# A change to a kernel

A Trainium2 kernel in raw Bass. Each change is traced through the code before it is run; then its result is given, and at the end why.

## The inputs

The reference program's inputs, by name, type and shape:

~~~text
x: float32 [128, 64, 128]
adj: float32 [64, 64]
L0_gnn_Wg0: float32 [128, 128]
L0_gnn_bg0: float32 [128]
L0_gnn_Wg1: float32 [128, 128]
L0_gnn_bg1: float32 [128]
L0_gnn_Wih: float32 [4, 512, 128]
L0_gnn_Whh: float32 [4, 512, 128]
L0_gnn_bih: float32 [4, 512]
L0_gnn_bhh: float32 [4, 512]
L0_ffn_router_w: float32 [32, 128]
L0_ffn_router_b: float32 [32]
L0_ffn_W1: float32 [32, 128, 32]
L0_ffn_b1: float32 [32, 32]
L0_ffn_W2: float32 [32, 32, 128]
L0_ffn_b2: float32 [32, 128]
L1_gnn_W1: float32 [128, 128]
L1_gnn_b1: float32 [128]
L1_gnn_W2: float32 [128, 128]
L1_gnn_b2: float32 [128]
L1_ffn_Wg: float32 [128, 8]
L1_ffn_bg: float32 [8]
L1_ffn_W1: float32 [8, 128, 512]
L1_ffn_b1: float32 [8, 512]
L1_ffn_W2: float32 [8, 512, 128]
L1_ffn_b2: float32 [8, 128]
~~~

## The kernel

This version passes the check below. Parts that the changes do not touch are left out, as marked.

~~~python
from contextlib import ExitStack
import concourse.bass as bass
from concourse import mybir
F32 = mybir.dt.float32
BF16 = mybir.dt.bfloat16
F32R = mybir.dt.float32r
I32 = mybir.dt.int32
ALU = mybir.AluOpType
ACT = mybir.ActivationFunctionType
AX = mybir.AxisListType
P = 128
D = 128
NODES = 64
BATCH = 128
TOK = BATCH * NODES
TILE = 512
NT = TOK // TILE
RING = 4
LAG = 3
GROUP = 4
SKIPS = 4
AFTER = 3
# ... lines 23 to 26 left out
EPS = 1e-5
SHIFTS = 24
BESIDE_LSTM = (5, 5, 4, 4)
BESIDE_FFN = ((2, 8),)
LEAF = 16
BIG = 2.0 ** 100
HALF_EXPONENT = float(0x1fbd1df5)
class Chain:
    def __init__(self, engine, sem):
        self.engine, self.sem, self.n = engine, sem, 0
    def made(self, ins):
        self.n += 1
        ins.then_inc(self.sem, 1)
        return self.n
    def wait(self, n):
        self.engine.wait_ge(self.sem, n)
    def __call__(self, ins):
        self.wait(self.made(ins))
    def restart(self):
        self.engine.sem_clear(self.sem)
        self.n = 0
def build(nc, xT, adj, adjT, wg, bg0, bg1, wihT, whhT, bih, bhh, rwT, rb, f0w1, f0b1, f0w2, f0b2,
          g1w, g1b1, g1b2, wgate, bgate, f1w1, f1b1, f1w2, f1b2, outT):
    with ExitStack() as ctx:
        def sb(name, shape, dt=F32):
            return ctx.enter_context(nc.sbuf_tensor(name, shape, dt))
        def sem(name):
            return ctx.enter_context(nc.semaphore(name))
        X = sb("X", [P, TOK])
        with ExitStack() as first:
            Hh, WL, W11, W21, W10, W20 = (first.enter_context(nc.sbuf_tensor(name, shape, F32)) for name, shape in (
                ("Hh", [P, TOK]),
                ("WL", [P, 2, SKIPS, 4, D]),
                ("W11", [P, E1, H1]), ("W21", [P, E1, C1, D]),
                ("W10", [P, C0, P]), ("W20", [P, C0, D])))
        W11H, W21H = sb("W11H", [P, E1, H1], F32R), sb("W21H", [P, E1, C1, D], F32R)
        W11L = sb("W11L", [P, E1, H1], F32R)
        NXH, NXL = sb("NXH", [P, GROUP, TILE], F32R), sb("NXL", [P, GROUP, TILE], F32R)
        HIDH, HIDL = sb("HIDH", [P, RING, TILE], F32R), sb("HIDL", [P, RING, TILE], F32R)
        W21L = sb("W21L", [P, E1, C1, D], F32R)
        WG = sb("WG", [P, 2, D])
        BG = sb("BG", [P, 2, D])
        WIH, WHH = WL[:, 0], WL[:, 1]
        BL = sb("BL", [P, 2, SKIPS, 4])
        RW = sb("RW", [P, E0])
        RB = sb("RB", [P, E0])
# ... lines 73 to 77 left out
        WGATE = sb("WGATE", [P, E1])
        BGATE = sb("BGATE", [P, E1])
# ... lines 80 to 92 left out
        MIX_A = sb("MIX_A", [P, P])
        MIX_U = sb("MIX_U", [P, P])
        MIX_UT = sb("MIX_UT", [P, P])
        CX = sb("CX", [P, GROUP, TILE])
        SQ = sb("SQ", [P, GROUP, TILE])
        RS = sb("RS", [P, GROUP, TILE])
        NX = sb("NX", [P, GROUP, TILE])
        PS = ctx.enter_context(nc.psum_tensor("PS", [P, 8, TILE], F32))
        LG = sb("LG", [P, GROUP * 4, E0])
# ... lines 102 to 104 left out
        RSTD = sb("RSTD", [P, GROUP * 4])
        OHT = RS[0:E0, :, :]
# ... lines 107 to 111 left out
        WB, PR = SQ[:, 0:2, :], SQ[:, 2:4, :]
        BLS = sb("BLS", [P, SKIPS, 4])
        GT = (CX, SQ)
        CC, TC, HS = RS[:, 0:2, :], RS[:, 2:4, :], NX[:, 0:2, :]
        bl_sum = sem("bl_sum")
        ld_adj, ld_x, ld_g, ld_w = sem("ld_adj"), sem("ld_x"), sem("ld_g"), sem("ld_w")
        ADJ = sb("ADJ", [NODES, NODES])
        ADJT = sb("ADJT", [NODES, NODES])
        mix_zero = sem("mix_zero")
        WLOADS = [
# ... lines 122 to 128 left out
        GLOADS = [(WG[:, :, :], wg), (BG[:, 0, :], bg0.partition_broadcast(P)), (BG[:, 1, :], bg1.partition_broadcast(P))]
        N_LOADS = len(WLOADS)
        G_LOADS = len(GLOADS) + 2
        QB = sb("QB", [P, NODES])
        YQ = sb("YQ", [NODES, 1])
        YB = sb("YB", [P, 1])
        QT = sb("QT", [NODES, NODES])
        sc = sb("sc", [P, 24])
        VC = sb("VC", [NODES, 4])
        ROW = sb("ROW", [P, NODES])
        OFF = sb("OFF", [P, NODES + 1])
        RSQ = sb("RSQ", [P, NODES])
        NE2 = sb("NE2", [P, 2, NODES])
        TMP = sb("TMP", [NODES, 2, NODES])
        HALF = NODES // 2
        CF = sb("CF", [P, 2, HALF])
        SCRATCH = sb("SCRATCH", [P, 15 * 3 * NODES])
        XB = SCRATCH[:, 0:HALF * SHIFTS].rearrange("p (i k) -> p i k", k=SHIFTS)
        GER = SCRATCH[:, HALF * SHIFTS:HALF * SHIFTS + 2 * NODES].rearrange("p (a b) -> p a b", a=2)
        STEPS0, STEPS1 = (SCRATCH[0:NODES, 1024 + 64 * k:1088 + 64 * k].rearrange("p (i a c) -> p i a c", a=2, c=2)
                          for k in range(2))
        TERMS = SCRATCH[0:NODES, 1152:1152 + 8 * LEAF].rearrange("p (c i a b) -> p c i a b", c=2, a=2, b=2)
        LAM = sb("LAM", [P, SHIFTS])
        REC = sb("REC", [P, SHIFTS])
        CNT = sb("CNT", [P, SHIFTS])
        ZZ = sb("ZZ", [NODES, 2, NODES])
        V6 = sb("V6", [NODES, 3, 2])
        AE = sb("AE", [NODES, 3])
        SC3 = sb("SC3", [NODES, 3, 3])
        lf = sb("lf", [NODES, 42, LEAF + 1])
        UU = sb("UU", [NODES, 2, NODES])
# ... lines 160 to 165 left out
        S = {}
        LN = "mean cent sq var sd rec spread norm "
# ... lines 168 to 173 left out
        L = {(p, n): sem(f"lstm{p}_{n}") for p in range(1, SKIPS + 1) for n in ("gate", "act", "fc", "ig", "c", "tc", "h")}
        stored = sem("stored")
        block = ctx.enter_context(nc.Block())
        def tok(t, n=TILE):
            return bass.ds(t * TILE, n)
        def plan(p):
            windows = NODES // p
            batches = {1: 8, 2: 16, 3: 16, 4: 32}[p]
            return windows, batches, BATCH // batches // 2
        BLOCK = 32
        def window(p, i, u, t):
            windows, batches, _ = plan(p)
            if p == 1:
                return Hh[:, bass.ds((i * 2 + u) * TILE, TILE)].rearrange("q (w b) -> q w b", b=batches)
            block, first = (i * 2 + u, 0) if batches == BLOCK else (i, u * batches)
            view = Hh[:, bass.ds(block * (BLOCK * NODES), BLOCK * NODES)].rearrange("q (n b) -> q n b", b=BLOCK)
            return view[:, t:t + (windows - 1) * p + 1:p, first:first + batches]
        def wide(x, p):
            windows, batches, _ = plan(p)
            return x[:, 0:windows * batches].rearrange("q (w b) -> q w b", b=batches)
        def by_batch(i, u):
            view = Hh[:, bass.ds(i * (BLOCK * NODES), BLOCK * NODES)].rearrange("q (n b) -> q b n", b=BLOCK)
            return view[:, u * (TILE // NODES):(u + 1) * (TILE // NODES), :]
        def batches_of(x):
            return x.rearrange("q (b n) -> q b n", n=NODES)
        GATES = (0, 2, 1, 3)
        def first_step(t):
            return 1 + 7 * t // 2
        def tiles_at(i, after):
            return [t for t in range(NT) if i - first_step(t) == after]
        assert first_step(NT - 1) + 7 <= NODES - 3
        @block.sync
        def _(sp):
            sp.dma_start(ADJ[:, :], adj).then_inc(ld_adj, 16)
            sp.dma_start(ADJT[:, :], adjT).then_inc(ld_adj, 16)
            for k in range(4):
                sp.dma_start(X[:, k * TOK // 4:(k + 1) * TOK // 4], xT[:, k * TOK // 4:(k + 1) * TOK // 4])\
                  .then_inc(ld_x, 16)
            for dst, src in GLOADS:
                sp.dma_start(dst, src).then_inc(ld_g, 16)
            sp.wait_ge(mix_zero, 1)
            for r in range(2):
                blk = slice(r * NODES, (r + 1) * NODES)
                sp.dma_start(MIX_A[blk, blk], adjT).then_inc(ld_g, 16)
            for dst, src in WLOADS:
                sp.dma_start(dst, src).then_inc(ld_w, 16)
            sp.wait_ge(mixes_ready, 1)
            for m, (mix, u) in enumerate(((MIX_U, 0), (MIX_UT, 1))):
                for r in range(2):
                    blk = slice(r * NODES, (r + 1) * NODES)
                    sp.dma_start(mix[blk, blk], UU[:, u, :]).then_inc(mixes_ready, 16)
            with sp.Fori(0, NT) as t:
                sp.wait_ge(S["f1", "out"], t + 1)
                sp.dma_start(outT[:, tok(t)], X[:, tok(t)]).then_inc(stored, 16)
            sp.wait_ge(stored, 16 * NT)
        @block.gpsimd
        def _(pool):
            g = nc.gpsimd
            ch = Chain(pool, adj_chain)
            g.memset(ident[:, :], 0.0)
            g.memset(ones[:, :], 1.0)
            g.memset(mean_w[:, :], 1.0 / D)
            g.memset(eps_c[:, 0:1], EPS)
            g.memset(eps_c[:, 1:2], 1e-30)
            ch(g.memset(MIX_A[:, :], 0.0))
            ch(g.affine_select(out=ident[:, :], in_=ident[:, :], compare_op=ALU.not_equal, fill=1.0, base=0,
                               pattern=[[-1, P]], channel_multiplier=1))
            g.drain().then_inc(consts, 1)
            g.nop().then_inc(mix_zero, 1)
            g.memset(ident_b[:, :], 0.0)
            g.memset(neg_sel[:, :, :], -BIG)
            g.memset(sel1[:, :, :, :], 1.0)
            g.memset(GW3[:, :, :, :], 0.0)
            g.iota(iota_e[:, :], [[1, E0]], base=-64, channel_multiplier=0, allow_small_or_imprecise_dtypes=True)
            g.iota(iota_k[:, :], [[1, SHIFTS]], base=1, channel_multiplier=0, allow_small_or_imprecise_dtypes=True)
            g.iota(iota_p[:, :], [[1, 1]], base=0, channel_multiplier=1, allow_small_or_imprecise_dtypes=True)
            g.memset(MIX_U[:, :], 0.0)
            ch(g.memset(MIX_UT[:, :], 0.0))
            g.affine_select(out=ident_b[:, :], in_=ident_b[:, :], compare_op=ALU.not_equal, fill=1.0, base=0,
                            pattern=[[-1, P]], channel_multiplier=1)
            ch(g.affine_select(out=neg_sel[:, :, :], in_=neg_sel[:, :, :], compare_op=ALU.is_ge, fill=0.0, base=0,
                               pattern=[[P, C0], [1, P]], channel_multiplier=-H0))
            ch(g.affine_select(out=neg_sel[:, :, :], in_=neg_sel[:, :, :], compare_op=ALU.is_gt, fill=0.0, base=H0,
                               pattern=[[-P, C0], [-1, P]], channel_multiplier=H0))
            for u in range(GROUP):
                ch(g.affine_select(out=sel1[:, u, :, :], in_=sel1[:, u, :, :], compare_op=ALU.is_ge, fill=0.0,
                                   base=-32 * u, pattern=[[-3, E1], [0, P]], channel_multiplier=1))
                ch(g.affine_select(out=sel1[:, u, :, :], in_=sel1[:, u, :, :], compare_op=ALU.is_gt, fill=0.0,
                                   base=32 * u + 3, pattern=[[3, E1], [0, P]], channel_multiplier=-1))
            g.drain().then_inc(consts, 1)
            pool.wait_ge(L[SKIPS, "h"], 2 + 2 * SKIPS * plan(SKIPS)[2])
            with pool.Fori(0, NT // GROUP) as i:
                for u in range(GROUP):
                    x = batches_of(X[:, tok(i * GROUP + u)])
                    g.tensor_tensor(x, x, by_batch(i, u), ALU.add).then_inc(S["f0", "res"], 1)
            with pool.Fori(0, NT // GROUP) as i:
                for u in range(GROUP):
                    pool.wait_ge(S["f0", "norm"], i * GROUP + u + 1)
                    g.tensor_copy(Hh[:, tok(i * GROUP + u)], NX[:, u, :]).then_inc(S["f0", "kept"], 1)
            g.nop().then_inc(S["f0", "room"], GROUP)
            with pool.Fori(0, NT // GROUP) as i:
                for u in range(GROUP):
                    t = i * GROUP + u
                    pool.wait_ge(S["f0", "relu"], i * GROUP + u + 1)
                    g.tensor_tensor(X[:, tok(t)], X[:, tok(t)], SQ[:, u, :], ALU.add).then_inc(S["f0", "room"], 1)
            pool.wait_ge(S["f0", "room"], GROUP + NT)
            g.nop().then_inc(S["f0", "out"], 1)
            for k, (w, high, low) in enumerate(((W11[:, :, :], W11H[:, :, :], W11L[:, :, :]),
                                                (W21[:, :, :, :], W21H[:, :, :, :], W21L[:, :, :, :]))):
                g.tensor_copy(high, w).then_inc(S["f1", "split"], 1)
                pool.wait_ge(S["f1", "split"], 2 * k + 1)
                g.tensor_tensor(low, w, high.bitcast(F32), ALU.subtract).then_inc(S["f1", "split"], 1)
        @block.vector
        def _(dve):
            v = nc.vector
            ch = Chain(dve, eig_v)
            dve.wait_ge(consts, 1)
            dve.wait_ge(ld_adj, 32)
            pe_n = [0]
            act_n = [0]
            def ask_pe(ins):
                pe_n[0] += 1
                ins.then_inc(eig_req, 1)
                dve.wait_ge(eig_pe, pe_n[0])
            def ask(ins):
                pe_n[0] += 1
                ins.then_inc(eig_req, 1)
            def root_twice(ins, x, out, tmp, step=None):
                act_n[0] += 1
                ins.then_inc(eig_sq, 1)
                if step is not None:
                    gnn_beside_root(step)
                dve.wait_ge(eig_act, act_n[0])
                ch(v.reciprocal(tmp, out))
                ch(v.scalar_tensor_tensor(out, tmp, x, out, ALU.mult, ALU.add))
            def blocks(x):
                return x.rearrange("p (q d) -> p q d", q=TILE // P)
            def row_bias(row):
                return row.unsqueeze(1).to_broadcast([P, TILE // P, D])
            def done(n, t):
                dve.wait_ge(S["g0", n], t + 1)
            def gnn_beside_row(step):
                if step == 0:
                    dve.wait_ge(ld_x, 64)
                    dve.wait_ge(ld_g, 16 * G_LOADS)
                for t in tiles_at(step, 1):
                    done("mean", t)
                    v.tensor_tensor(CX[:, t % 4, :], X[:, tok(t)], PS[:, 2, :], ALU.subtract).then_inc(S["g0", "cent"], 1)
                for t in tiles_at(step, 6):
                    done("y2", t)
                    v.tensor_tensor(blocks(SQ[:, t % 4, :]), blocks(PS[:, 6, :]), row_bias(BG[:, 1, :]), ALU.add)\
                     .then_inc(S["g0", "y2s"], 1)
                for t in tiles_at(step, 3):
                    done("sd", t)
                    cols = slice(4 * (t % 4), 4 * (t % 4) + 4)
                    v.reciprocal(RSTD[:, cols], RSTD[:, cols]).then_inc(S["g0", "rec"], 1)
            def gnn_beside_root(step):
                for t in tiles_at(step, 3):
                    done("rec", t)
                    done("y1", t)
                    for q in range(TILE // P):
                        last = v.scalar_tensor_tensor(SQ[:, t % 4, q * P:(q + 1) * P], PS[:, 4, q * P:(q + 1) * P],
                                                      RSTD[:, 4 * (t % 4) + q:4 * (t % 4) + q + 1], BG[:, 0, :],
                                                      ALU.mult, ALU.add)
                    last.then_inc(S["g0", "y1s"], 1)
            LOW, UP = slice(0, NODES), slice(NODES, P)
            def s(k):
                return sc[LOW, k:k + 1]
            def both(k):
                return sc[:, k:k + 1]
            def absolute(out, x):
                return v.scalar_tensor_tensor(out, x, -1.0, x, ALU.mult, ALU.max)
# ... lines 346 to 365 left out
            def lrow(k, a=0, b=LEAF):
                return lf[:, k, a:b]
            def one(k):
                return lf[:, k, 0:1]
# ... lines 370 to 398 left out
                def after(n):
                    yield
                    lc.wait(n)
# ... lines 402 to 525 left out
            DR, ER, EP = ROW[LOW, :], OFF[LOW, 1:], OFF[LOW, 0:NODES]
# ... lines 527 to 564 left out
                joint = st.made(v.scalar_tensor_tensor(XB[UP, HALF - 1, :], REC[UP, :], NE2[UP, 0, HALF:HALF + 1],
                                                       XB[UP, HALF - 1, :], ALU.mult, ALU.add))
                yield
                st.wait(joint)
                negative = st.made(v.tensor_scalar(XB, XB, 0.0, None, ALU.is_lt))
                yield
                st.wait(negative)
                counted = st.made(v.tensor_reduce(CNT[:, :], XB.rearrange("p i k -> p k i"), AX.X, ALU.add))
                yield
                st.wait(counted)
                moved = st.made(v.tensor_scalar(REC[LOW, :], CNT[UP, :], -1.0, None, ALU.mult))
                yield
                st.wait(moved)
                flagged = st.made(v.scalar_tensor_tensor(CNT[LOW, :], CNT[LOW, :], iota_p[:, 0:1], REC[LOW, :],
                                                         ALU.subtract, ALU.is_le))
                yield
                st.wait(flagged)
                place = st.made(v.tensor_reduce(s(4), CNT[LOW, :], AX.X, ALU.add))
                yield
                st.wait(place)
                st(v.scalar_tensor_tensor(s(2), s(4), s(3), s(2), ALU.mult, ALU.add))
                st(v.tensor_scalar(s(3), s(3), 1.0 / (SHIFTS + 1), None, ALU.mult))
                st(v.tensor_copy(sc[UP, 2:4], sc[LOW, 2:4]))
            def bisect_and_sweep(passes, sweeps):
                with dve.Fori(0, passes):
                    st = Chain(dve, sturm_v)
                    lc = Chain(dve, leaf_v)
                    st.restart()
                    lc.restart()
                    counting = halves(st)
                    def sturm_step():
                        next(counting, None)
                    for _ in leaf_sweeps(lc, sweeps):
                        sturm_step()
                    for _ in counting:
                        pass
            def at(st, n, g, u=0, per=1):
                dve.wait_ge(S[st, n], g * (GROUP * per) + u + 1)
            def centre(st, g):
                for u in range(GROUP):
                    at(st, "mean", g, u)
                    v.tensor_tensor(CX[:, u, :], X[:, tok(g * GROUP + u)], PS[:, u, :], ALU.subtract)\
                     .then_inc(S[st, "cent"], 1)
            def normalise(st, g):
                dve.wait_ge(S[st, "sd"], g + 1)
                v.reciprocal(RSTD[:, :], RSTD[:, :]).then_inc(S[st, "rec"], 1)
                for u in range(GROUP):
                    at(st, "spread", g, u)
                    v.tensor_tensor(NX[:, u, :], CX[:, u, :], PS[:, 4 + u, :], ALU.mult).then_inc(S[st, "norm"], 1)
            dve.wait_ge(ld_w, 16 * N_LOADS)
            v.tensor_tensor(BLS[:, :, :], BL[:, 0, :, :], BL[:, 1, :, :], ALU.add).then_inc(bl_sum, 1)
            def passes_beside_lstm():
                st = Chain(dve, sturm_v)
                lc = Chain(dve, leaf_v)
                for sweeps in BESIDE_LSTM:
                    counting = halves(st)
                    for _ in leaf_sweeps(lc, sweeps):
                        next(counting, None)
                        yield
                    for _ in counting:
                        yield
            eigenvalues = passes_beside_lstm()
            def beside_lstm(pieces):
                for _ in range(pieces):
                    next(eigenvalues, None)
            for p in range(1, SKIPS + 1):
                windows, batches, pairs = plan(p)
                cols = windows * batches
                v.nop().then_inc(L[p, "h"], 2)
                for i in range(pairs):
                    for t in range(p):
                        pieces = 3 if t == 0 else 7 if p == 3 else 10
                        for u in range(2):
                            n = i * (2 * p) + (2 * t + u)
                            gate = lambda k: GT[u][:, k, 0:cols]
                            c, tc = CC[:, u, 0:cols], TC[:, u, 0:cols]
                            beside_lstm(pieces)
                            dve.wait_ge(L[p, "act"], n + 3)
                            if t == 0:
                                v.tensor_tensor(c, gate(0), gate(2), ALU.mult).then_inc(L[p, "c"], 1)
                            else:
                                v.tensor_tensor(c, c, gate(1), ALU.mult).then_inc(L[p, "fc"], 1)
                                v.tensor_tensor(gate(0), gate(0), gate(2), ALU.mult).then_inc(L[p, "fc"], 1)
                                dve.wait_ge(L[p, "fc"], i * (4 * (p - 1)) + 4 * (t - 1) + 2 * u + 2)
                                v.tensor_tensor(c, c, gate(0), ALU.add).then_inc(L[p, "c"], 1)
                        for u in range(2):
                            n = i * (2 * p) + (2 * t + u)
                            beside_lstm(pieces)
                            dve.wait_ge(L[p, "tc"], n + 1)
                            h = window(p, i, u, p - 1) if t == p - 1 else wide(HS[:, u, :], p)
                            v.tensor_tensor(h, wide(GT[u][:, 3, :], p), wide(TC[:, u, :], p), ALU.mult)\
                             .then_inc(L[p, "h"], 1)
            for _ in eigenvalues:
                pass
            def first_of(eq, one, width, peak, source, small):
                iota = iota_e[:, 0:width].unsqueeze(1).to_broadcast([P, GROUP * 4, width])
                def spread(x):
                    return x.unsqueeze(2).to_broadcast([P, GROUP * 4, width])
                small(v.tensor_reduce(M16[:, peak, :], source, AX.X, ALU.max))
                small(v.tensor_tensor(eq, source, spread(M16[:, peak, :]), ALU.is_ge))
                small(v.tensor_tensor(eq, eq, iota, ALU.mult))
                small(v.tensor_reduce(M16[:, 5, :], eq, AX.X, ALU.min))
                small(v.tensor_tensor(one, spread(M16[:, 5, :]), iota, ALU.is_equal))
            dve.wait_ge(L[SKIPS, "h"], 2 + 2 * SKIPS * plan(SKIPS)[2])
            def inverse(g):
                dve.wait_ge(S["f0", "sd"], g + 1)
                v.reciprocal(RSTD[:, :], RSTD[:, :]).then_inc(S["f0", "rec"], 1)
            def logits(g):
                for u in range(GROUP):
                    at("f0", "spread", g, u)
                    v.tensor_tensor(NX[:, u, :], CX[:, u, :], PS[:, 4 + u, :], ALU.mult).then_inc(S["f0", "norm"], 1)
                dve.wait_ge(S["f0", "lg"], g + 1)
                v.tensor_tensor(LG[:, :, :], PS[:, 4, :].rearrange("p (b e) -> p b e", e=E0),
                                RB[:, :].unsqueeze(1).to_broadcast([P, GROUP * 4, E0]), ALU.add)\
                 .then_inc(S["f0", "lgs"], 1)
            def choice(g):
                dve.wait_ge(S["f0", "lgs"], g + 1)
                first_of(EQ0[:, :, :], ONE0[:, :, :], E0, 0, LG[:, :, :], Chain(dve, S["f0", "small"]))
                v.nop().then_inc(S["f0", "oh"], 1)
            centre("f0", 0)
            inverse(0)
            with dve.Fori(0, NT // GROUP - 1) as g:
                dve.sem_clear(S["f0", "small"])
                logits(g)
                centre("f0", g + 1)
                choice(g)
                inverse(g + 1)
                dve.wait_ge(S["f0", "kept"], g * GROUP + GROUP)
            dve.sem_clear(S["f0", "small"])
            logits(NT // GROUP - 1)
            choice(NT // GROUP - 1)
            dve.wait_ge(S["f0", "kept"], NT)
            for passes, sweeps in BESIDE_FFN:
                bisect_and_sweep(passes, sweeps)
            lam = s(17)
            ch(v.tensor_scalar(s(5), s(3), (SHIFTS + 1) / 2.0, None, ALU.mult))
            ch(v.tensor_tensor(lam, s(2), s(5), ALU.add))
# ... lines 702 to 707 left out
            CUTS = slice(LEAF - 1, 3 * LEAF, LEAF)
            BELOW = slice(LEAF, 3 * LEAF + 1, LEAF)
            def three(k, per=1):
                return SCRATCH[LOW, k * 3 * NODES:(k + per) * 3 * NODES].rearrange("p (m j) -> p m j", m=3)
            D3, E3, P3, NE3, QQ, RR = three(0), three(1), three(2), three(3, 2), three(5, 2), three(7, 2)
            GM, EQ, CD, CU, ZD, ZU = (three(k) for k in range(9, 15))
# ... lines 714 to 736 left out
            def ends(t, i):
                return t[:, :, i:2 * NODES - i:last - 2 * i]
# ... lines 739 to 776 left out
            def cut(c, torn, sign, live):
                ch(v.tensor_scalar(s(6), ER[:, c:c + 1], 0.0, 0.5, ALU.is_ge, ALU.subtract))
                ch(v.tensor_scalar(s(6), s(6), 2.0, None, ALU.mult))
                ch(v.scalar_tensor_tensor(s(7), ZD[:, 0, c + 1:c + 2], s(6), ZD[:, 0, c:c + 1], ALU.mult, ALU.add))
                ch(v.tensor_scalar(sign, s(7), 0.0, 0.5, ALU.is_lt, ALU.subtract))
                ch(absolute(ZU[:, 0, 0:2], ZD[:, torn, c:c + 2]))
                ch(v.tensor_reduce(s(7), ZU[:, 0, 0:2], AX.X, ALU.max))
                ch(v.tensor_tensor(s(7), s(7), ER[:, c:c + 1], ALU.mult))
                ch(absolute(s(7), s(7)))
                ch(v.tensor_tensor(live, s(7), s(18), ALU.is_gt))
# ... lines 787 to 793 left out
            def choose(out, a, b, flag):
                ch(v.tensor_tensor(s(2), a, b, ALU.subtract))
                ch(v.scalar_tensor_tensor(out, s(2), flag, b, ALU.mult, ALU.add))
# ... lines 797 to 806 left out
            dve.wait_ge(S["f0", "out"], 1)
            with dve.Fori(0, NT // GROUP) as g:
                centre("g1", g)
                normalise("g1", g)
# ... lines 811 to 826 left out
            def spread(x):
                return x.unsqueeze(2).to_broadcast([P, GROUP * 4, E1])
            def by_tile(x):
                return x.rearrange("p (u q) e -> p u q e", u=GROUP)
            def part(k):
                return GW3[:, :, :, k:3 * E1:3].rearrange("p q u e -> p u q e")
            GATE = (
# ... lines 834 to 848 left out
            DEVIATION = (
# ... lines 850 to 858 left out
            WEIGHTS = (
# ... lines 860 to 902 left out
                if k == 95:
                    v.tensor_copy(part(2), by_tile(rest)).then_inc(S["f1", "w3"], 1)
                if k == CHUNKS - C1:
                    dve.wait_ge(S["f1", "wT"], n + 1)
                    v.tensor_copy(WT3[:, :], PS[:, 3, :]).then_inc(S["f1", "wTs"], 1)
            CHUNKS = GROUP * E1 * C1
            def main(g, n):
                for k in range(CHUNKS + LAG):
                    if k < CHUNKS:
                        at("f1", "act", g, k, E1 * C1)
                        v.tensor_tensor(HIDL[:, k % RING, :], NX[:, k % RING, :], HIDH[:, k % RING, :].bitcast(F32),
                                        ALU.subtract).then_inc(S["f1", "low"], 1)
                    ke = (k - LAG) // C1
                    if k >= LAG and (k - LAG) % C1 == C1 - 1:
                        u, e = ke // E1, ke % E1
                        at("f1", "used", g, ke * C1 + C1 - 1, E1 * C1)
                        at("f1", "wbs", g, ke, E1)
                        v.scalar_tensor_tensor(PR[:, e % 2, :], PS[:, 6 + e % 2, :], B21[:, e:e + 1], WB[:, e % 2, :],
                                               ALU.add, ALU.mult).then_inc(S["f1", "prod"], 1)
                        at("f1", "prod", g, ke + 2, E1)
                        last = v.tensor_tensor(X[:, tok(g * GROUP + u)], X[:, tok(g * GROUP + u)], PR[:, e % 2, :], ALU.add)
                        if e == E1 - 1:
                            last.then_inc(S["f1", "out"], 1)
                    if n is not None:
                        prepare(k, n)
            dve.wait_ge(S["g1", "out"], NT)
            dve.wait_ge(S["f1", "split"], 4)
            v.nop().then_inc(S["f1", "prod"], 2)
            for k in range(CHUNKS + 2):
                prepare(k, 0, (3, 4, 5, 6))
            with dve.Fori(0, NT // GROUP - 1) as g:
                main(g, g + 1)
            main(NT // GROUP - 1, None)
        @block.scalar
        def _(act):
            a = nc.scalar.activation
            for n in range(1 + NODES - 2):
                act.wait_ge(eig_sq, n + 1)
                x, out = (sc[0:NODES, 3:4], sc[0:NODES, 4:5]) if n == 0 else (sc[:, 8:9], sc[:, 9:10])
                a(out, x, ACT.Sqrt, bias=eps_c[0:NODES if n == 0 else P, 1:2]).then_inc(eig_act, 1)
                for t in tiles_at(n - 1, 7):
                    act.wait_ge(S["g0", "m2"], t + 1)
                    a(by_batch(t // GROUP, t % GROUP), batches_of(PS[:, 7, :]), ACT.Relu).then_inc(S["g0", "out"], 1)
                for t in tiles_at(n - 1, 4):
                    act.wait_ge(S["g0", "m1"], t + 1)
                    a(RS[:, t % 4, :], PS[:, 5, :], ACT.Relu).then_inc(S["g0", "g"], 1)
                for t in tiles_at(n - 1, 1):
                    act.wait_ge(S["g0", "cent"], t + 1)
                    a(SQ[:, t % 4, :], CX[:, t % 4, :], ACT.Square).then_inc(S["g0", "sq"], 1)
                for t in tiles_at(n - 1, 2):
                    act.wait_ge(S["g0", "var"], t + 1)
                    a(RSTD[:, 4 * (t % 4):4 * (t % 4) + 4], PS[:, 2, 0:4], ACT.Sqrt, bias=eps_c[:, 0:1])\
                        .then_inc(S["g0", "sd"], 1)
            def at(st, n, g, u=0, per=1):
                act.wait_ge(S[st, n], g * (GROUP * per) + u + 1)
            def squares(st, g):
                for u in range(GROUP):
                    at(st, "cent", g, u)
                    a(SQ[:, u, :], CX[:, u, :], ACT.Square).then_inc(S[st, "sq"], 1)
            def deviations(st, g):
                at(st, "var", g, GROUP - 1)
                a(RSTD[:, :], PS[:, 4, 0:GROUP * 4], ACT.Sqrt, bias=eps_c[:, 0:1]).then_inc(S[st, "sd"], 1)
            act.wait_ge(bl_sum, 1)
            a(warm[:, :], eps_c[:, 0:1], ACT.Sigmoid)
            for p in range(1, SKIPS + 1):
                windows, batches, pairs = plan(p)
                cols = windows * batches
                if p > 1:
                    act.wait_ge(L[p - 1, "h"], 2 + 2 * (p - 1) * plan(p - 1)[2])
                nc.scalar.nop().then_inc(L[p, "act"], 2)
                with act.Fori(0, pairs) as i:
                    for t in range(p):
                        for u in range(2):
                            n = i * (2 * p) + (2 * t + u)
                            act.wait_ge(L[p, "h"], n + 1)
                            for m, k in enumerate(GATES):
                                if k == 1 and t == 0:
                                    continue
                                per = i * (2 * (4 * p - 1)) + ((0 if t == 0 else 6 + 8 * (t - 1)) + u * (3 if t == 0 else 4))
                                act.wait_ge(L[p, "gate"], per + (m + 1 if t or m < 2 else m))
                                last = a(GT[u][:, k, 0:cols], PS[:, 4 * u + k, 0:cols], ACT.Tanh if k == 2 else ACT.Sigmoid,
                                         bias=BLS[:, p - 1, k:k + 1])
                            last.then_inc(L[p, "act"], 1)
                        for u in range(2):
                            n = i * (2 * p) + (2 * t + u)
                            act.wait_ge(L[p, "c"], n + 1)
                            a(TC[:, u, 0:cols], CC[:, u, 0:cols], ACT.Tanh).then_inc(L[p, "tc"], 1)
            a(warm[:, :], eps_c[:, 0:1], ACT.Sqrt)
            def statistics(g):
                squares("f0", g)
                at("f0", "var", g, GROUP - 1)
                a(RSTD[:, :], PS[:, 0, 0:GROUP * 4], ACT.Sqrt, bias=eps_c[:, 0:1]).then_inc(S["f0", "sd"], 1)
            def flags(g):
                for u in range(GROUP):
                    at("f0", "ohT", g, u)
                    a(NOT0[:, tok(g * GROUP + u)], PS[0:E0, 4 + u, :], ACT.Copy, scale=-1.0, bias=1.0)\
                        .then_inc(S["f0", "nots"], 1)
            statistics(0)
            with act.Fori(0, NT // GROUP - 1) as g:
                statistics(g + 1)
                flags(g)
            flags(NT // GROUP - 1)
            nc.scalar.nop().then_inc(S["f0", "bank"], GROUP)
            act.wait_ge(S["f0", "nots"], NT)
            with act.Fori(0, NT // GROUP) as g:
                for u in range(GROUP):
                    a(OHT[:, u, :], NOT0[:, tok(g * GROUP + u)], ACT.Copy, scale=-1.0, bias=1.0)\
                        .then_inc(S["f0", "flags"], 1)
                for k in range(GROUP * C0 + AFTER):
                    if k < GROUP * C0:
                        at("f0", "hid", g, k, C0)
                        if k >= 4:
                            at("f0", "o", g, k - 4, C0)
                        a(CX[:, k % 4, :], PS[:, k % 4, :], ACT.Relu, bias=B10[:, k % C0:k % C0 + 1])\
                            .then_inc(S["f0", "act"], 1)
                    if k >= C0 + AFTER - 1 and (k - AFTER + 1) % C0 == 0:
                        u = (k - AFTER + 1) // C0 - 1
                        at("f0", "fin", g, u)
                        at("f0", "room", g, u)
                        a(SQ[:, u, :], PS[:, 4 + u, :], ACT.Relu).then_inc(S["f0", "relu"], 1)
                        at("f0", "relu", g, u)
                        nc.scalar.nop().then_inc(S["f0", "bank"], 1)
            with act.Fori(0, NT // GROUP) as g:
                squares("g1", g)
                deviations("g1", g)
                for u in range(GROUP):
                    at("g1", "m1", g, u)
                    a(RS[:, u, :], PS[:, 4 + u, :], ACT.Relu, bias=G1B1[:, 0:1]).then_inc(S["g1", "g"], 1)
            CHUNKS = GROUP * E1 * C1
            def prepare(k, n, banks=(3, 3, 3, 3)):
                for u in range(GROUP):
                    if k == 11 * u + 2:
                        at("f1", "cent", n, u)
                        a(RS[:, u, :], CX[:, u, :], ACT.Square).then_inc(S["f1", "sq"], 1)
                    if k == 11 * u + 6:
                        at("f1", "var", n, u)
                        a(RSTD[:, 4 * u:4 * u + 4], PS[:, banks[u], 0:4], ACT.Copy).then_inc(S["f1", "vars"], 1)
# ... lines 1040 to 1061 left out
            for k in range(CHUNKS + 1):
                prepare(k, 0, (3, 4, 5, 6))
            with act.Fori(0, NT // GROUP - 1) as g:
                main(g, g + 1)
            main(NT // GROUP - 1, None)
        @block.tensor
        def _(pe):
# ... lines 1069 to 1072 left out
            def asked():
                requests[0] += 1
                pe.wait_ge(eig_req, requests[0])
            def variance(out, squares):
                for q in range(TILE // P):
                    last = mm(out[:, q:q + 1], squares[:, q * P:(q + 1) * P], mean_w[:, 0:1], start=True, stop=True)
                return last
            def spread(out, u):
                for q in range(TILE // P):
                    b = 4 * u + q
                    last = mm(out[:, q * P:(q + 1) * P], RSTD[:, b:b + 1].broadcast_to([P, P]), ident[:, :],
                              start=True, stop=True)
                return last
            def used(n, t):
                if t:
                    pe.wait_ge(S["g0", n], t)
            def made(n, t):
                pe.wait_ge(S["g0", n], t + 1)
            def by_blocks(bank, src, weight, t, n):
                for q in range(TILE // P):
                    last = mm(PS[:, bank, q * P:(q + 1) * P], src[:, t % 4, q * P:(q + 1) * P], weight, start=True, stop=True)
                last.then_inc(S["g0", n], 1)
            def gnn_after_row(step):
                for t in tiles_at(step, 6):
                    made("y2s", t)
                    used("out", t)
                    by_blocks(7, SQ, MIX_A[:, :], t, "m2")
                for t in tiles_at(step, 5):
                    made("g", t)
                    used("y2s", t)
                    by_blocks(6, RS, WG[:, 1, :], t, "y2")
                for t in tiles_at(step, 0):
                    used("sd", t)
                    mm(PS[:, 2, :], mean_w[:, :], X[:, tok(t)], start=True, stop=True).then_inc(S["g0", "mean"], 1)
                for t in tiles_at(step, 2):
                    used("y1s", t)
                    by_blocks(4, CX, WG[:, 0, :], t, "y1")
                    made("sq", t)
                    variance(PS[:, 2, 0:4], SQ[:, t % 4, :]).then_inc(S["g0", "var"], 1)
                for t in tiles_at(step, 3):
                    made("y1s", t)
                    used("g", t)
                    by_blocks(5, SQ, MIX_A[:, :], t, "m1")
            asked()
            mm(PS[0:NODES, 0, 0:NODES], ones[0:NODES, 0:NODES], TMP[:, 1, :], start=True, stop=True).then_inc(eig_pe, 1)
            for i in range(NODES):
                asked()
                mm(PS[:, 0, i:NODES], YQ[:, 0:1].broadcast_to([NODES, P]), QB[0:NODES, i:], start=True, stop=True)\
                    .then_inc(eig_pe, 1)
                if i == 0:
                    pe.wait_ge(ld_x, 64)
                    pe.wait_ge(ld_g, 16 * G_LOADS)
                if i < NODES - 2:
                    gnn_after_row(i)
                if i == NODES - 2:
                    mm(PS[0:NODES, 1, 0:NODES], QB[0:NODES, :], I64, start=True, stop=True)
            def at(st, n, g, u=0, per=1):
                pe.wait_ge(S[st, n], g * (GROUP * per) + u + 1)
            def moments(st, g):
                for u in range(GROUP):
                    mm(PS[:, u, :], mean_w[:, :], X[:, tok(g * GROUP + u)], start=True, stop=True)\
                        .then_inc(S[st, "mean"], 1)
                for u in range(GROUP):
                    at(st, "sq", g, u)
                    variance(PS[:, 4, 4 * u:4 * u + 4], SQ[:, u, :]).then_inc(S[st, "var"], 1)
                pe.wait_ge(S[st, "rec"], g + 1)
                for u in range(GROUP):
                    spread(PS[:, 4 + u, :], u).then_inc(S[st, "spread"], 1)
            def by_tokens(st, g, src, ready, weight, bank, made):
                for u in range(GROUP):
                    at(st, ready, g, u)
                    for q in range(TILE // P):
                        last = mm(PS[:, bank + u, q * P:(q + 1) * P], src[:, u, q * P:(q + 1) * P], weight,
                                  start=True, stop=True)
                    last.then_inc(S[st, made], 1)
            def gnn(st, weights, mixes):
                with pe.Fori(0, NT // GROUP) as g:
                    moments(st, g)
                    by_tokens(st, g, NX, "norm", weights[:, 0, :], 0, "y1")
                    pe.wait_ge(mixes_ready, 1 + 4 * 16)
                    by_tokens(st, g, SQ, "y1s", mixes[0][:, :], 4, "m1")
                    by_tokens(st, g, RS, "g", weights[:, 1, :], 0, "y2")
                    by_tokens(st, g, SQ, "y2s", mixes[1][:, :], 4, "m2")
                    at(st, "out", g, GROUP - 1)
            pe.wait_ge(rows_read, 1)
            pe.wait_ge(S["g0", "out"], NT)
            pe.wait_ge(ld_w, 16 * N_LOADS)
            for p in range(1, SKIPS + 1):
                windows, batches, pairs = plan(p)
                if p > 1:
                    pe.wait_ge(L[p - 1, "h"], 2 + 2 * (p - 1) * plan(p - 1)[2])
                with pe.Fori(0, pairs) as i:
                    for t in range(p):
                        for u in range(2):
                            n = i * (2 * p) + (2 * t + u)
                            gates = [k for k in GATES if t or k != 1]
                            pe.wait_ge(L[p, "act"], n + 1)
                            for k in gates:
                                ins = mm(wide(PS[:, 4 * u + k, :], p), WIH[:, p - 1, k, :], window(p, i, u, t),
                                         start=True, stop=(t == 0))
                                if t == 0:
                                    ins.then_inc(L[p, "gate"], 1)
                            if t:
                                pe.wait_ge(L[p, "h"], n + 1)
                                for k in gates:
                                    mm(wide(PS[:, 4 * u + k, :], p), WHH[:, p - 1, k, :], wide(HS[:, u, :], p),
                                       start=False, stop=True).then_inc(L[p, "gate"], 1)
            pe.wait_ge(L[SKIPS, "h"], 2 + 2 * SKIPS * plan(SKIPS)[2])
            def statistics(g):
                pe.wait_ge(S["f0", "res"], g * GROUP + GROUP)
                for u in range(GROUP):
                    mm(PS[:, u, :], mean_w[:, :], X[:, tok(g * GROUP + u)], start=True, stop=True)\
                        .then_inc(S["f0", "mean"], 1)
                for u in range(GROUP):
                    at("f0", "sq", g, u)
                    variance(PS[:, 0, 4 * u:4 * u + 4], SQ[:, u, :]).then_inc(S["f0", "var"], 1)
            def logits(g):
                pe.wait_ge(S["f0", "rec"], g + 1)
                for u in range(GROUP):
                    spread(PS[:, 4 + u, :], u).then_inc(S["f0", "spread"], 1)
                for u in range(GROUP):
                    at("f0", "norm", g, u)
                    for q in range(TILE // P):
                        b = 4 * u + q
                        last = mm(PS[:, 4, b * E0:(b + 1) * E0], NX[:, u, q * P:(q + 1) * P], RW[:, :],
                                  start=True, stop=True)
                last.then_inc(S["f0", "lg"], 1)
            def flags(g):
                pe.wait_ge(S["f0", "oh"], g + 1)
                for u in range(GROUP):
                    for q in range(TILE // P):
                        last = mm(PS[0:E0, 4 + u, q * P:(q + 1) * P], ONE0[:, 4 * u + q, :], ident[:, :],
                                  start=True, stop=True)
                    last.then_inc(S["f0", "ohT"], 1)
                pe.wait_ge(S["f0", "nots"], g * GROUP + GROUP)
            statistics(0)
            with pe.Fori(0, NT // GROUP - 1) as g:
                logits(g)
                statistics(g + 1)
                flags(g)
            logits(NT // GROUP - 1)
            flags(NT // GROUP - 1)
            pe.wait_ge(S["f0", "kept"], NT)
            def experts(g):
                LAG = 2
                for k in range(GROUP * C0 + LAG):
                    if k < GROUP * C0:
                        u, c = k // C0, k % C0
                        if k >= 4:
                            at("f0", "act", g, k - 4, C0)
                        mm(PS[:, k % 4, :], W10[:, c, :], Hh[:, tok(g * GROUP + u)], start=True, stop=False)
                        mm(PS[:, k % 4, :], neg_sel[:, c, :], NOT0[:, tok(g * GROUP + u)], start=False, stop=True)\
                            .then_inc(S["f0", "hid"], 1)
                    if k >= LAG:
                        j = k - LAG
                        u, c = j // C0, j % C0
                        if c == 0:
                            at("f0", "bank", g, u)
                        at("f0", "act", g, j, C0)
                        mm(PS[:, 4 + u, :], W20[:, c, :], CX[:, j % 4, :], start=(c == 0), stop=False)\
                            .then_inc(S["f0", "o"], 1)
                        if c == C0 - 1:
                            at("f0", "flags", g, u)
                            mm(PS[:, 4 + u, :], B20[:, :], OHT[:, u, :], start=False, stop=True)\
                                .then_inc(S["f0", "fin"], 1)
            with pe.Fori(0, NT // GROUP - 1) as g:
                experts(g)
            asked()
# ... lines 1241 to 1252 left out
            CHUNKS = GROUP * E1 * C1
            def product(out, wh, wl, xh, xl, start, stop):
                mm(out, wh, xh, start=start, stop=False)
                mm(out, wl, xh, start=False, stop=False)
                return mm(out, wh, xl, start=False, stop=stop)
# ... lines 1258 to 1315 left out
            for k in range(CHUNKS):
                prepare(k, 0, (3, 4, 5, 6))
            with pe.Fori(0, NT // GROUP - 1) as g:
                main(g, g + 1)
            main(NT // GROUP - 1, None)
def kernel(x, adj, L0_gnn_Wg0, L0_gnn_bg0, L0_gnn_Wg1, L0_gnn_bg1, L0_gnn_Wih, L0_gnn_Whh, L0_gnn_bih, L0_gnn_bhh,
           L0_ffn_router_w, L0_ffn_router_b, L0_ffn_W1, L0_ffn_b1, L0_ffn_W2, L0_ffn_b2, L1_gnn_W1, L1_gnn_b1,
           L1_gnn_W2, L1_gnn_b2, L1_ffn_Wg, L1_ffn_bg, L1_ffn_W1, L1_ffn_b1, L1_ffn_W2, L1_ffn_b2):
    import numpy as np
    import concourse.bacc as bacc
    from concourse.bass_utils import run_bass_kernel_spmd
    def n(a):
        return np.asarray(a)
    def lstm_w(w):
        return n(w).transpose(2, 0, 1).reshape(D, SKIPS, 4, D)
    def lstm_b(b):
        return n(b).reshape(SKIPS, 4, D).transpose(2, 0, 1)
    arrays = dict(
        xT=n(x).reshape(TOK, D).T, adj=n(adj), adjT=n(adj).T,
# ... lines 1335 to 1347 left out
    args = [nc.dram_tensor(k, a.shape, mybir.dt.from_np(a.dtype), kind="ExternalInput").ap()
            for k, a in arrays.items()]
    args.append(nc.dram_tensor("outT", (D, TOK), F32, kind="ExternalOutput").ap())
# ... lines 1351 to 1354 left out
~~~

## The check

Each version is built for the chip and then run in the instruction-level simulator with its race detector on. The run must end, and the outputs must be finite and agree with the reference within bounds. A version can fail by a data race, a semaphore race, a deadlock, NaN or inf, wrong values, a read of memory that it has not written, or a refusal by the build. The simulator fills memory that was never written with NaN and refuses most reads of bytes that still belong to an earlier tile.

## Change 1, to the kernel above

~~~diff
--- before.py
+++ after.py
@@ -261,8 +261,9 @@
                 ch(g.affine_select(out=sel1[:, u, :, :], in_=sel1[:, u, :, :], compare_op=ALU.is_gt, fill=0.0,
                                    base=32 * u + 3, pattern=[[3, E1], [0, P]], channel_multiplier=-1))
             g.drain().then_inc(consts, 1)
-            pool.wait_ge(L[SKIPS, "h"], 2 + 2 * SKIPS * plan(SKIPS)[2])
-            with pool.Fori(0, NT // GROUP) as i:
+            halves_of = NT // GROUP // plan(SKIPS)[2]
+            for i in range(NT // GROUP):
+                pool.wait_ge(L[SKIPS, "h"], 2 + 2 * SKIPS * (i // halves_of + 1))
                 for u in range(GROUP):
                     x = batches_of(X[:, tok(i * GROUP + u)])
                     g.tensor_tensor(x, x, by_batch(i, u), ALU.add).then_inc(S["f0", "res"], 1)
@@ -630,6 +631,8 @@
             for p in range(1, SKIPS + 1):
                 windows, batches, pairs = plan(p)
                 cols = windows * batches
+                if p > 1:
+                    dve.wait_ge(L[p - 1, "h"], 2 + 2 * (p - 1) * plan(p - 1)[2])
                 v.nop().then_inc(L[p, "h"], 2)
                 for i in range(pairs):
                     for t in range(p):
@@ -968,7 +971,7 @@
                 windows, batches, pairs = plan(p)
                 cols = windows * batches
                 if p > 1:
-                    act.wait_ge(L[p - 1, "h"], 2 + 2 * (p - 1) * plan(p - 1)[2])
+                    act.wait_ge(L[p - 1, "act"], 2 + 2 * (p - 1) * plan(p - 1)[2])
                 nc.scalar.nop().then_inc(L[p, "act"], 2)
                 with act.Fori(0, pairs) as i:
                     for t in range(p):
@@ -1159,9 +1162,10 @@
             pe.wait_ge(ld_w, 16 * N_LOADS)
             for p in range(1, SKIPS + 1):
                 windows, batches, pairs = plan(p)
-                if p > 1:
-                    pe.wait_ge(L[p - 1, "h"], 2 + 2 * (p - 1) * plan(p - 1)[2])
                 with pe.Fori(0, pairs) as i:
+                    if p > 1:
+                        before = 2 * (p - 1) * plan(p - 1)[2] // pairs
+                        pe.wait_ge(L[p - 1, "h"], i * before + (before + 2))
                     for t in range(p):
                         for u in range(2):
                             n = i * (2 * p) + (2 * t + u)
~~~

### Trace

1. The hunks, in order.
   - Pool: the residual `Fori` becomes a Python loop, and each `i` waits on `L[4,"h"]`. It touches X, Hh and `S["f0","res"]`.
   - DVE: for p > 1 a wait on the full `L[p-1,"h"]` comes before the nop that adds 2 to `L[p,"h"]`.
   - ACT: the wait before its nop on `L[p,"act"]` moves from `L[p-1,"h"]` to `L[p-1,"act"]`.
   - PE: the wait on the full `L[p-1,"h"]` becomes a wait per pair. It touches Hh and all eight PSUM banks.

2. Constants. TOK = 8192 and NT = 16. `plan` gives pairs 8, 4, 4, 2 and cols 512, 512, 336, 512. The final `L[p,"h"]` is 2 + 2·p·pairs, that is 18, 18, 26, 18. ACT increments `L[p,"act"]` once per (t, u) after its 2, so the totals are the same.

3. Do the PE thresholds cover the Hh columns read?
   - p=2: `before` = 2·1·8//4 = 4, so the waits are 6, 10, 14, 18. Pair i reads block i, 2048 columns. In p=1 each pair writes two 512-column tiles, so block 0 is finished by pairs 0 and 1: 2 + 4 = 6. The last pair gives 18.
   - p=3: `before` = 2·2·4//4 = 4, with waits 6 to 18. Each p=2 pair gives 4 increments and writes block i, which p=3 pair i reads.
   - p=4: `before` = 2·3·4//2 = 12, with waits 14 and 26. Pair 0 reads blocks 0 and 1, which p=3 pairs 0 and 1 finish at 2 + 12 = 14.
   
   Nodes untouched by phase p-1 were written in earlier phases. The new `dve.wait_ge(L[p - 1, "h"], ...)` puts those before any `L[p,"h"]` count. Every threshold is exact.

4. Can DVE overwrite Hh that PE, running early, is reading? In phase p-1, DVE's remaining writes are in later blocks than the one PE has been admitted to. In phase p, `h = window(p, i, u, p - 1)` follows the `tc`, `act` and `gate` chain of the same pair and u, and hence PE's reads. The two u values take different batches or blocks. No overlap remains.

5. Can PE overwrite PSUM that ACT still reads? PE waits `L[p,"act"]` ≥ n+1, met at first by ACT's nop. The Trainium skill's PSUM page warns that a nop can increment before earlier engine work completes. Here `act.wait_ge(L[p - 1, "act"], 2 + 2 * (p - 1) * plan(p - 1)[2])` stands before it: 18 for p=2, 18 for p=3, 26 for p=4. That count arrives only when the last gate activation of p-1 has completed, and the ACT queue is strict FIFO. Banks 0 to 7 are therefore free; DVE's printed LSTM lines read none of them.

6. ACT no longer waits for DVE's last h. Does it overwrite GT while DVE multiplies `GT[u][:, 3, :]` by TC? Before writing GT in phase p, ACT runs `act.wait_ge(L[p, "h"], n + 1)`, which is 1 for n=0. The only source of that 1 is DVE's nop, now behind DVE's wait on the full `L[p-1,"h"]`. Without that DVE wait the nop could fire early; with it GT is free. TC is rewritten after `L[p,"c"]`, later still. HS is rewritten by DVE in phase p, when PE's reads for p-1 have already led to the final h.

7. Is there a cycle? DVE waits on increments it has already issued, and ACT likewise. PE's early matmuls of phase p wait only on `act` and on counts of p-1 that DVE reaches without phase p. At t=1 PE waits `L[p,"h"]` ≥ 3, which DVE supplies after its t=0 step. All increments of `L[p,"h"]` come from DVE in sequence and no clear of it is printed, so each threshold has one meaning.

8. Pool: `halves_of` = 4//2 = 2. Trips 0 and 1 wait for 10, trips 2 and 3 for 18. At p=4 each pair gives 8 increments and writes blocks 2i and 2i+1, so 10 covers blocks 0 and 1, read by `by_batch(0..1, u)`. PE only reads Hh meanwhile, and DVE writes blocks 2 and 3. X was last read by the g0 work, before the LSTM on PE and DVE, ordered through the `L` chain. `res` still reaches 16; PE needs 18 on `L[4,"h"]` and then `res`. The operands are SBUF, legal for Pool, and integer indices fit `bass.ds`.

9. Left out: `halves` and `leaf_sweeps`, which run beside the LSTM; the diff leaves them alone. The riskiest new access is ACT writing GT at the start of phase p, closed by DVE's new wait before its nop. The next is PE's early PSUM write, closed by the `L[p-1,"act"]` wait. No fault was found, so a pass is expected.

Verdict before the run: it passes the check (chance of passing: 91 in 100).

### Result

The version passed the check. It also gave the right result on a Trainium2 chip.

## Why change 1 passed

A near version failed with a data race:

~~~text
RaceCondition: Single-core race (core 0)
WRITE(SQ) without proper synchronization with prior op READ(SQ) which is DVE instruction #1809, but this WRITE is only synchronized with DVE instructions through #1807.
Prior Instruction I-3034 : DVE TensorTensor wait:S[lstm1_tc]>=16 out=[dt.float32@Hh_set+7680:[[8192, 128], [1, 512]]] in=[dt.float32@SQ_set+1536:[[2048, 128], [1, 512]], dt.float32@RS_set+1536:[[2048, 128], [1, 512]]] op=AluOpType.mult  update:S[lstm1_h]++1
[cut]
~~~

From that version to this one:

~~~diff
--- before.py
+++ after.py
@@ -632,4 +632,6 @@
                 windows, batches, pairs = plan(p)
                 cols = windows * batches
+                if p > 1:
+                    dve.wait_ge(L[p - 1, "h"], 2 + 2 * (p - 1) * plan(p - 1)[2])
                 v.nop().then_inc(L[p, "h"], 2)
                 for i in range(pairs):
~~~

The easiest place to break is ACT's first gate write of a new phase. GT is `(CX, SQ)`. DVE's last multiply of a phase still reads `GT[u][:, 3, :]`, while ACT now waits only on `L[p - 1, "act"]`, which says nothing about that read. ACT's guard on DVE is `act.wait_ge(L[p, "h"], n + 1)`, 1 and 2 for the first two n, and `v.nop().then_inc(L[p, "h"], 2)` meets both. Its wait on `L[p, "gate"]` does not cover the read either, because PE now starts the first pair at 6, 6 or 14 of `L[p - 1, "h"]`, short of the final count.

The rule comes from the skill's PSUM page: a nop is a sequencer instruction, and its increment may fire while earlier engine work is in flight. `dve.wait_ge(L[p - 1, "h"], 2 + 2 * (p - 1) * plan(p - 1)[2])` holds the nop until every multiply of the phase before has completed (18 for p=2).

The near version differs only by lacking that wait. Its message names the read: I-3034, waiting `lstm1_tc` >= 16, reading SQ at 1536 = 3·512 (gate 3, u=1) and writing Hh at 7680 = 15·512, the last p=1 tile. The racing WRITE(SQ) is ordered only through #1807, not #1809. The writer is cut off; likely it is ACT's first write of gate 3 for u=1 in p=2, since gates 0 and 2 lie in other columns of SQ. In the starting kernel ACT's own wait on `L[p - 1, "h"]` protected this.

The trace in hindsight. The forecast was right. Step 6 decided it: it named GT, the count met by DVE's nop, and the new DVE wait that holds the nop back, and it said that "the nop could fire early" without that wait. The near version's race on SQ confirms this. Recounted: final `L[p,"h"]` values 18, 18, 26, 18; PE thresholds 6 to 18, 6 to 18, then 14 and 26; Pool thresholds 10 and 18. The pass settles, for the simulator, the early PE reads of Hh, the PSUM reuse and the per-half Pool waits; the chip run gave the right result as well. Step 9 leaves `halves` and `leaf_sweeps` unseen, and the diff does not alter them.

To carry over. When a phase-end wait is narrowed from a consumer's semaphore to a producer's own, check every buffer that the consumer still reads. If the remaining guard is met by a nop's increment, check that the nop itself waits for those reads to complete.
